# A change to a kernel

A Trainium2 kernel in raw Bass. Each change is traced through the code before it is run; then its result is given, and at the end why.

## The inputs

From the reference program:

~~~python
kernel_name = 'mk_perceiver_d1_seqx_r8_1e815f'
~~~

The reference program's inputs, by name, type and shape:

~~~text
x: float32 [64, 32, 128]
ctx_1024: float32 [64, 257, 128]
mask_Bx1xSxS2_ik1: int32 [64, 1, 32, 257]
L0_xattn_w_out: float32 [128, 128]
L0_xattn_b_out: float32 [128]
L0_attn_Wq: float32 [128, 128]
L0_attn_bq: float32 [128]
L0_attn_Wk: float32 [128, 128]
L0_attn_bk: float32 [128]
L0_attn_Wv: float32 [128, 128]
L0_attn_bv: float32 [128]
L0_attn_Wo: float32 [128, 128]
L0_attn_norm_w: float32 [8]
L0_ffn_Wr: float32 [128, 8]
L0_ffn_W1: float32 [8, 128, 512]
L0_ffn_b1: float32 [8, 512]
L0_ffn_W2: float32 [8, 512, 128]
L0_ffn_b2: float32 [8, 128]
~~~

## The kernel

This version passes the check below. Parts that the changes do not touch are left out, as marked.

~~~python
import concourse.bass as bass
from concourse import mybir
from contextlib import ExitStack
import numpy as np
B, S, D = 64, 32, 128
SK = 257
H, DH = 16, 8
# ... lines 8 to 14 stand in the diff
ETF = 6
LN_EPS = 1e-5
RMS_EPS = float(np.finfo(np.float32).eps)
XSCALE = float(np.float32(1.0) / np.sqrt(np.float32(D)))
BIG = 1.0035028776097996e22
CONST_PARTS = [("ident", P), ("head16", H), ("head4", 4), ("hsame", 32), ("causal", S), ("cos", DH), ("sin", DH),
               ("before", P), ("ones", P), ("pick", GB * P), ("diag16", 16), ("tileno", ET), ("rev", E), ("fill", NT)]
# ... lines 22 to 57 left out
def perceiver_block(nc, x, ctx, mask, w_out_t, b_out, wqkv_t, bqkv, wo_t, norm_w, wr, w1, b1, w2, b2, consts, out, xs_dram, ys_dram):
# ... lines 59 to 61 left out
    AX = mybir.AxisListType
    ds = bass.ds
    stack = ExitStack()
    with stack:
        def sb(name, shape, dt=fp32):
            return stack.enter_context(nc.sbuf_tensor(name, shape, dt))
        def sem(name):
            return stack.enter_context(nc.semaphore(name))
        def after(eng, s, value):
            if isinstance(value, int) and value <= 0:
                return
            eng.wait_ge(s, value)
        C = sb("C", [P, CONST_N])
        def const(name, rows=P):
            lo, hi = CONST_AT[name]
            return C[0:rows, lo:hi]
        ident = const("ident")
        X = sb("X", [P, NT, D])
        XB = sb("XB", [P, NT, D])
        bout_bc = sb("bout_bc", [P, D])
        wout_sb = sb("wout_sb", [P, D])
# ... lines 83 to 89 stand in the diff
        pick_bf = sb("pick_bf", [P, GB, P], bf16)
        area = [sb(f"area{k}", [P, 4096]) for k in range(2)]
        KN, PN = GB * SK, 4 * (SK + 1)
        attn_area = sb("attn_area", [P, 2 * KN + 2 * PN])
        V = [area[1][:, 2048 + 1024 * u:3072 + 1024 * u].rearrange("p (k b d) -> p k b d", k=2, b=GB) for u in range(2)]
# ... lines 95 to 99 left out
        QB = [area[0][:, 2048 * u:2048 * (u + 1)].rearrange("p (b h q) -> p b h q", b=GB, h=H) for u in range(2)]
# ... lines 101 to 106 left out
        PLS = sb("PLS", [16, P])
        VLX = sb("VLX", [16, GB, P])
        PT = [[area[1][:, 1024 * k + 512 * v:1024 * k + 512 * v + 512] for v in range(2)] for k in range(2)]
        OSB = sb("OSB", [P, 512])
# ... lines 111 to 122 stand in the diff
        QS = [attn_area[:, GB * H * S * u:GB * H * S * (u + 1)].rearrange("p (b n) -> p b n", b=GB) for u in range(2)]
        PS = [sb(f"PS{u}", [P, H * S]) for u in range(2)]
        PM = [sb(f"PM{u}", [P, H * S]) for u in range(2)]
        OM2 = [sb(f"OM2{u}", [P, 4, P]) for u in range(2)]
# ... lines 127 to 148 left out
        R = stack.enter_context(nc.psum_tensor("R", [P, 4, 512], fp32))
        T, O, M = ([stack.enter_context(nc.psum_tensor(f"T{k}", [P, 512], fp32)) for k in range(2)],
                   stack.enter_context(nc.psum_tensor("O", [P, 512], fp32)),
                   stack.enter_context(nc.psum_tensor("M", [P, 512], fp32)))
        c_in = sem("c_in"); x_in = sem("x_in"); kl_in = sem("kl_in"); vl_in = sem("vl_in"); w_in = sem("w_in"); wb_in = sem("wb_in")
        moe_in = sem("moe_in")
        v_in = [[sem(f"v_in{h}{u}") for u in range(2)] for h in range(2)]
        mk_in = [sem(f"mk_in{u}") for u in range(2)]
        ln_st = sem("ln_st"); ln_a = sem("ln_a"); ln_b = sem("ln_b"); ln_c = sem("ln_c"); ln_var = sem("ln_var"); ln_eps = sem("ln_eps"); ln_pow = sem("ln_pow"); ln_rs = sem("ln_rs")
        mh_set = sem("mh_set"); xb_ready = sem("xb_ready"); pk_ready = sem("pk_ready")
        ktl_tr = sem("ktl_tr"); ktl_all = sem("ktl_all")
        rows_done = sem("rows_done"); max_done = sem("max_done"); exp_done = sem("exp_done")
        tr0 = sem("tr0"); tr1 = sem("tr1"); ev0 = sem("ev0"); ev1 = sem("ev1"); pv_done = sem("pv_done")
        mb_ready = sem("mb_ready"); xh_ready = sem("xh_ready"); ktl_ready = sem("ktl_ready")
        kt_tr = sem("kt_tr"); kt_ready = sem("kt_ready"); qt_tr = sem("qt_tr"); qt_ready = sem("qt_ready"); qb_ready = sem("qb_ready")
        plc = sem("plc"); plt = sem("plt"); pl_ready = sem("pl_ready"); vlx_ready = sem("vlx_ready"); left_done = sem("left_done")
        rz_done = sem("rz_done"); a_ready = sem("a_ready"); zm_done = sem("zm_done"); osb_ready = sem("osb_ready"); om_ready = sem("om_ready")
# ... lines 166 to 172 stand in the diff
        y2_done = sem("y2_done"); x2_done = sem("x2_done")
        xm_ready = sem("xm_ready"); xm_tr = sem("xm_tr"); xmt_ready = sem("xmt_ready"); lg_done = sem("lg_done"); lg_tiles = sem("lg_tiles")
        dve_step = sem("dve_step"); le_in = sem("le_in"); le_ready = sem("le_ready"); oh_ready = sem("oh_ready"); cnt_done = sem("cnt_done"); slot_ready = sem("slot_ready"); te_ready = sem("te_ready")
        scattered = sem("scattered"); xc_ready = sem("xc_ready"); xs_in0 = sem("xs_in0"); xs_in1 = sem("xs_in1")
        xs_tr = sem("xs_tr"); xst_ready = sem("xst_ready"); up_done = sem("up_done"); hb_ready = sem("hb_ready"); hg_ready = sem("hg_ready")
        ht_tr = sem("ht_tr"); ht_ready = sem("ht_ready"); down_done = sem("down_done"); ys_ready = sem("ys_ready"); ys_out = sem("ys_out")
        yg_in = [sem(f"yg_in{t}") for t in range(NT)]; res_ready = sem("res_ready"); out_sent = sem("out_sent")
        block = stack.enter_context(nc.Block())
        def tiles(eng, body, count=NT):
            body(0, 0)
            body(1, 1)
            with eng.Fori(1, count // 2) as i:
                body(2 * i, 0)
                body(2 * i + 1, 1)
            if count % 2:
                body(count - 1, 0)
        def attention_stages(eng, body):
# ... lines 190 to 198 left out
            body(NT, 0, cur=False)
            body(NT + 1, 1, cur=False, mid=False)
            body(NT + 2, 0, cur=False, mid=False)
        def expert_stages(eng, body):
            def stage(j, u):
                if isinstance(j, int):
                    body(j, u, j < ET, 1 <= j <= ET, 2 <= j <= ET + 1, j >= 3)
                else:
                    body(j, u, True, True, True, True)
            for j in range(ETF):
                stage(j, j % 2)
            with eng.Fori(ETF // 2, ET // 2) as i:
                stage(2 * i, 0)
                stage(2 * i + 1, 1)
# ... lines 213 to 225 stand in the diff
        def _(sp):
            sp.dma_start(C[:, :], consts).then_inc(c_in, 16)
            sp.dma_start(X[:, :, :], x.rearrange("(t b) q d -> (b q) t d", b=GB)).then_inc(x_in, 16)
            sp.dma_start(kl_rows[:, :], ctx[:, SK - 1, :]).then_inc(kl_in, 16)
            def rows_of(v, n):
                return v.rearrange("(a n) -> a n", a=1).broadcast_to([P, n])
            def group(G, u, cur, nxt, prev):
                if nxt:
                    w = 1 - u
                    after(sp, mb_ready, G)
                    sp.dma_start(MK[w][:, :], mask[ds(4 * (G + 1), GB), 0, :, :].rearrange("b q k -> (b q) k")).then_inc(mk_in[w], 16)
                    for half in range(2):
                        after(sp, pv_done, 4 * G - 2 + 2 * half)
                        src = ctx[ds(4 * (G + 1) + 2 * half, 2), :, :]
# ... lines 240 to 242 left out
                if isinstance(G, int) and G == -1:
                    sp.dma_start(bout_bc[:, :], b_out.rearrange("(a n) -> a n", a=1).broadcast_to([P, D])).then_inc(wb_in, 16)
                    sp.dma_start(wout_sb[:, :], w_out_t).then_inc(w_in, 16)
                    sp.dma_start(wqkv_sb[:, :], wqkv_t).then_inc(bw_in, 16)
                    sp.dma_start(wo_sb[:, :], wo_t).then_inc(bw_in, 16)
                    sp.dma_start(bqkv_bc[:, :], rows_of(bqkv, 3 * D)).then_inc(bw_in, 16)
                    sp.dma_start(nw_bc[:, :], rows_of(norm_w, DH)).then_inc(bw_in, 16)
                    sp.dma_start(wr_sb[:, :], wr).then_inc(bw_in, 16)
# ... lines 251 to 253 left out
                    sp.dma_start(xs_dram.rearrange("(j p) d -> p j d", p=P), zrow[:, :].rearrange("p (a d) -> p a d", a=1).broadcast_to([P, ET, D])).then_inc(xs_zero, 16)
                    for b in range(GB):
                        sp.dma_start(VLR[4 * b:4 * b + 4, :, :],
                                     ctx.rearrange("(t b) k d -> b k t d", b=GB)[b:b + 1, SK - 1, :, :].broadcast_to([4, NT, D])).then_inc(vl_in, 16)
# ... lines 258 to 272 left out
        @block.vector
        def _(dve):
            def ln_stats(r):
# ... lines 276 to 292 stand in the diff
            dve.wait_ge(c_in, 16)
            nc.vector.tensor_copy(pick_bf[:, :, :], const("pick").rearrange("p (b n) -> p b n", b=GB)).then_inc(pk_ready, 1)
            dve.wait_ge(ktl_tr, 1)
            nc.vector.tensor_copy(KTL[:, :], T[0][:, 0:B]).then_inc(ktl_all, 1)
            dve.wait_ge(ktl_all, 1)
            nc.vector.tensor_tensor(XB[:, :, :], X[:, :, :], bout_bc[:, :].rearrange("p (a d) -> p a d", a=1).broadcast_to([P, NT, D]), ALU.add).then_inc(xb_ready, 1)
# ... lines 299 to 304 stand in the diff
                        for pair in range(2):
# ... lines 306 to 316 stand in the diff
                        nc.vector.tensor_copy(PT[1][(s + 1) % 2][:, :], T[1][:, :]).then_inc(ev1, 1)
                    if s == 0 and nxt:
                        after(dve, rows_done, 16 * G)
                        dve.wait_ge(mk_in[w], 8 * (G + 3 - w))
                        nc.vector.tensor_scalar(MB[w][:, :], MK[w][:, :], 0.0, -BIG, ALU.is_equal, ALU.mult).then_inc(mb_ready, 1)
                        nc.vector.tensor_copy(KT[w][:, :, SK - 1], KTL[:, ds(4 * (G + 1), GB)]).then_inc(ktl_ready, 1)
# ... lines 323 to 328 stand in the diff
                        dve.wait_ge(plt, G)
# ... lines 330 to 335 stand in the diff
                    if s == 1 and nxt:
                        dve.wait_ge(qt_tr, G + 2)
                        after(dve, qb_ready, 4 * (G + 1))
                        nc.vector.tensor_copy(QT[:, :], M[:, P:2 * P]).then_inc(qt_ready, 1)
                    if s == 2 and prev:
                        dve.wait_ge(zm_done, G)
                        dve.wait_ge(osb_ready, G)
# ... lines 343 to 393 stand in the diff
                    dve.wait_ge(z_done, t - 2)
                    after(dve, y2_done, t - 4)
                    nc.vector.tensor_tensor(OM2[v][:, :, :].rearrange("p h (b q) -> p b h q", b=GB), R[:, :, 0:P].rearrange("p b (h q) -> p b h q", h=4),
                                            const("head4").rearrange("p (a h c) -> p a h c", a=1, c=1).broadcast_to([P, GB, 4, S]), ALU.mult).then_inc(om2_ready, 1)
                if cur:
                    dve.wait_ge(kq_ready, t + 1)
                    after(dve, s_done, t - 1)
                    for b in (2, 3):
                        nc.vector.tensor_tensor(QS[u][:, b, :].rearrange("p (h q) -> p h q", h=H),
                                                KQ[u][:, P + b * S:P + (b + 1) * S].rearrange("p (a q) -> p a q", a=1).broadcast_to([P, H, S]),
                                                const("head16").rearrange("p (h a) -> p h a", a=1).broadcast_to([P, H, S]), ALU.mult).then_inc(qsd_ready, 1)
                if mid:
                    dve.wait_ge(ps_ready, t)
                    after(dve, z_done, t - 2)
                    nc.vector.tensor_tensor(PM[v][:, :].rearrange("p (h q) -> p h q", q=S), PS[v][:, :].rearrange("p (h q) -> p h q", q=S),
                                            const("causal").rearrange("p (a q) -> p a q", a=1).broadcast_to([P, 16, S]), ALU.mult).then_inc(pm_ready, 1)
                if end:
                    dve.wait_ge(y2_done, t - 2)
                    nc.vector.tensor_tensor(X[:, one(t - 3), :], M[:, 0:D].rearrange("p (a d) -> p a d", a=1), XB[:, one(t - 3), :], ALU.add).then_inc(x2_done, 1)
                    dve.wait_ge(x2_done, t - 2)
                    nc.vector.bn_stats(stats[:, one(t - 3), :], X[:, one(t - 3), :]).then_inc(ln_st, 1)
# ... lines 415 to 424 stand in the diff
            def step(ins):
                count[0] += 1
                ins.then_inc(dve_step, 1)
                dve.wait_ge(dve_step, count[0])
            TT, TS, RED = nc.vector.tensor_tensor, nc.vector.tensor_scalar, nc.vector.tensor_reduce
            def per_e(v):
                return v[:, :].rearrange("p (t a) -> p t a", a=1).broadcast_to([P, NT, E])
            dve.wait_ge(lg_done, NT)
            step(nc.vector.tensor_copy(LG[:, :, :], O[:, 0:NT * E].rearrange("p (t e) -> p t e", e=E)))
            step(RED(r1[:, :], LG[:, :, :], AX.X, ALU.max))
            TT(LE[:, :, :], LG[:, :, :], per_e(r1), ALU.subtract).then_inc(le_in, 1)
            dve.wait_ge(le_ready, 1)
            step(RED(r2[:, :], LP[:, :, :], AX.X, ALU.add))
            step(nc.vector.reciprocal(r1[:, :], r2[:, :]))
# ... lines 439 to 445 left out
            nc.vector.tensor_copy(SL[:, :, :], M[:, 0:NT * E].rearrange("p (t e) -> p t e", e=E)).then_inc(dve_step, 1)
# ... lines 447 to 477 left out
            def expert(j, u, cur, up, turn, down):
                v = 1 - u
                if up:
# ... lines 481 to 483 left out
                    nc.vector.tensor_tensor(HB[v][:, :].rearrange("p (a f) -> p a f", a=1), R[:, v:v + 1, :], B1[:, one(e), :], ALU.add).then_inc(hb_ready, 1)
                if down:
                    e = dve.value_load(te[0:1, one(j - 3)], min_val=0, max_val=E - 1)
                    dve.wait_ge(down_done, j - 2)
                    nc.vector.tensor_tensor(YS[:, one(j - 3), :], (O, M)[v][:, 0:D].rearrange("p (a d) -> p a d", a=1), B2[:, one(e), :], ALU.add).then_inc(ys_ready, 1)
            expert_stages(dve, expert)
            for t in range(NT):
                dve.wait_ge(yg_in[t], 16)
                nc.vector.scalar_tensor_tensor(YG[:, t, :], YG[:, t, :], pmax[:, t:t + 1], X[:, t, :], ALU.mult, ALU.add).then_inc(res_ready, 1)
        @block.scalar
        def _(act):
            def group(G, u, cur, nxt, prev):
                w = 1 - u
                for s in range(GB):
                    n = 4 * G + s
                    if s == 2 and prev:
                        act.wait_ge(left_done, G)
                        nc.scalar.activation(OSB[:, :], O[:, :], ACT.Copy).then_inc(osb_ready, 1)
                    if cur:
                        after(act, tr1, n - 1)
                        after(act, plc, n - 1)
                        for g in range(4):
                            act.wait_ge(max_done, 2 * n + g // 2 + 1)
                            nc.scalar.activation(PR[s % 2][:, g, 0:SK], R[:, g, 0:SK], ACT.Exp, bias=NM[s % 2][:, g:g + 1],
                                                 accum_out=ZS[u][:, 4 * s + g:4 * s + g + 1]).then_inc(exp_done, 1)
                    if (cur if s else prev):
                        act.wait_ge(tr0, n)
                        after(act, pv_done, n - 2)
                        nc.scalar.activation(PT[0][(s + 1) % 2][:, :], T[0][:, :], ACT.Copy).then_inc(ev0, 1)
                    if s == 0 and cur:
                        act.wait_ge(kt_tr, 2 * G + 2)
                        nc.scalar.activation(KT[u][:, 2:4, 0:2 * P], M[:, :].rearrange("p (b k) -> p b k", b=2), ACT.Copy).then_inc(kt_ready, 1)
                    if s == 3 and nxt:
# ... lines 517 to 532 stand in the diff
                    act.wait_ge(qk_tr, t + 1)
                    after(act, s_done, t - 1)
                    nc.scalar.activation(KQ[u][:, :], O[:, 0:2 * P], ACT.Copy).then_inc(kq_ready, 1)
                if mid:
                    after(act, z_done, t - 2)
                    nc.scalar.activation(VS[v][:, :].rearrange("p (a d) -> p a d", a=1), QKV[:, one(t - 1), 2 * D:3 * D], ACT.Copy).then_inc(vs_ready, 1)
                    act.wait_ge(s_done, t)
                    after(act, pm_ready, t - 2)
                    nc.scalar.activation(PS[v][:, :], T[v][:, :], ACT.Square, scale=1.0 / DH).then_inc(ps_ready, 1)
            attention_stages(act, attend)
            def router_in(t, u):
                act.wait_ge(xm_tr, t + 1)
                after(act, lg_done, t - 1)
                nc.scalar.activation(XNT[u][:, :], T[u][:, 0:P], ACT.Copy).then_inc(xmt_ready, 1)
# ... lines 547 to 549 left out
            def expert(j, u, cur, up, turn, down):
                v = 1 - u
                if cur:
                    act.wait_ge(xs_tr, j + 1)
                    after(act, up_done, j - 1)
                    nc.scalar.activation(XST[u][:, :], T[u][:, 0:P], ACT.Copy).then_inc(xst_ready, 1)
# ... lines 556 to 559 left out
                if turn:
                    act.wait_ge(ht_tr, j - 1)
                    after(act, down_done, j - 3)
                    nc.scalar.activation(HT[u][:, :, :], R[:, 2 + u, :].rearrange("p (c n) -> p c n", c=FC), ACT.Copy).then_inc(ht_ready, 1)
            expert_stages(act, expert)
        @block.gpsimd
        def _(pool):
            nc.gpsimd.memset(zrow[:, :], 0.0).then_inc(zr_set, 1)
# ... lines 568 to 574 stand in the diff
            pool.wait_ge(vl_in, 64)
            def group(G, u, cur, nxt, prev):
                w = 1 - u
                for s in range(GB):
                    n = 4 * G + s
                    if cur:
                        pool.wait_ge(exp_done, 4 * n + 4)
                        nc.gpsimd.tensor_tensor(PLG[u][:, 4 * s:4 * s + 4], PR[s % 2][:, :, SK - 1], const("ones")[:, 0:4], ALU.mult).then_inc(plc, 1)
                    if s == 0 and prev:
                        nc.gpsimd.tensor_tensor(VLX[:, :, :].rearrange("p b (g c) -> p b g c", g=4),
# ... lines 585 to 590 stand in the diff
                            after(pool, rows_done, 16 * G)
                        for b in (2 * s - 4, 2 * s - 3):
                            nc.gpsimd.tensor_tensor(QB[w][:, b, :, :],
# ... lines 594 to 622 stand in the diff
                    for b in (0, 1):
                        nc.gpsimd.tensor_tensor(QS[u][:, b, :].rearrange("p (h q) -> p h q", h=H),
# ... lines 625 to 632 stand in the diff
                nc.gpsimd.indirect_dma_start(xs_dram, bass.IndirectOffsetOnAxis(ap=slot[:, t:t + 1].bitcast(u32), axis=0), XB[:, t, :], None).then_inc(scattered, 16)
            pool.wait_ge(xs_in0, 16)
            def expert(j, u, cur, up, turn, down):
                if cur:
                    if isinstance(j, int) and j == ETF - 1:
                        pool.wait_ge(xs_in1, 16)
                    after(pool, xs_tr, j - 1)
                    nc.gpsimd.tensor_tensor(XC[u][:, :].rearrange("p (a d) -> p a d", a=1), XS[:, one(j), :],
                                            const("ones").rearrange("p (a d) -> p a d", a=1), ALU.mult).then_inc(xc_ready, 1)
# ... lines 642 to 646 left out
        def _(pe):
            pe.wait_ge(c_in, 16)
            pe.wait_ge(kl_in, 16)
            nc.tensor.transpose(T[0][:, 0:B], kl_rows[:, :], ident[0:B, 0:B]).then_inc(ktl_tr, 1)
# ... lines 651 to 653 left out
            def group(G, u, cur, nxt, prev):
                w = 1 - u
                for s in range(GB):
                    n = 4 * G + s
                    if cur:
# ... lines 659 to 661 left out
                        if s in (0, 2):
                            pe.wait_ge(kt_ready, 2 * G + 1 + s // 2)
                        pe.wait_ge(qb_ready, n + 1)
                        for g in range(4):
                            after(pe, exp_done, 4 * n - 3 + g)
                            nc.tensor.matmul(R[:, g, 0:SK], QB[u][:, s, 4 * g:4 * g + 4, :], KT[u][:, s, :], start=True, stop=False)
                            nc.tensor.matmul(R[:, g, 0:SK], pick_bf[:, s, :], MB[u][:, :], start=False, stop=True).then_inc(rows_done, 1)
# ... lines 669 to 688 left out
                    if s == 0 and cur:
                        pe.wait_ge(v_in[1][u], 16 * (G + 2 - u))
                        for b in range(2):
                            for kt in range(2):
                                last = nc.tensor.transpose(M[:, (2 * b + kt) * P:(2 * b + kt + 1) * P], V[u][:, kt, b + 2, :], ident)
                        last.then_inc(kt_tr, 1)
                    if s == 3 and nxt:
                        after(pe, x1_done, G)
                        if not prev:
                            pe.wait_ge(qt_ready, G + 2)
                        pe.wait_ge(v_in[0][w], 16 * (G + 3 - w))
                        for b in range(2):
                            for kt in range(2):
# ... lines 702 to 707 stand in the diff
                            pe.wait_ge(x1_done, G - 1)
# ... lines 709 to 714 stand in the diff
                    if s == 2 and prev:
# ... lines 716 to 721 stand in the diff
                    if (cur if s >= 2 else prev):
                        pe.wait_ge(ev0, n - 1)
                        pe.wait_ge(ev1, n - 1)
                        if s == 2 and prev:
# ... lines 726 to 728 left out
                        for kt in range(2):
                            for g in range(4):
                                last = nc.tensor.matmul(O[32 * g:32 * g + 32, b * P:(b + 1) * P], vv[:, kt, b, 32 * g:32 * g + 32],
# ... lines 732 to 756 stand in the diff
                if mid:
                    pe.wait_ge(kq_ready, t)
                    after(pe, ps_ready, t - 2)
                    pe.wait_ge(qsd_ready, 2 * t)
                    pe.wait_ge(qsp_ready, 2 * t)
                    for b in range(GB):
                        last = nc.tensor.matmul(T[v][32 * b:32 * b + 32, :], KQ[v][:, 32 * b:32 * b + 32], QS[v][:, b, :], start=True, stop=True)
                    last.then_inc(s_done, 1)
                zs = (isinstance(t, int) and 2 <= t <= NT + 1) or not isinstance(t, int)
# ... lines 766 to 771 left out
                if end:
                    for h in range(4):
                        last = nc.tensor.matmul(M[:, 0:D], OM2[v][:, h, :], wo_sb[:, :], start=(h == 0), stop=(h == 3))
                    last.then_inc(y2_done, 1)
                if zs:
                    for b in range(GB):
                        for g in range(4):
                            last = nc.tensor.matmul(R[32 * g:32 * g + 32, b, 0:P], VS[u][32 * b:32 * b + 32, 32 * g:32 * g + 32],
# ... lines 780 to 782 left out
            def logits(t, u):
                pe.wait_ge(xmt_ready, t + 1)
                nc.tensor.matmul(O[:, ds(E * t, E)], XNT[u][:, :], wr_sb[:, :], start=True, stop=True).then_inc(lg_done, 1)
# ... lines 786 to 792 stand in the diff
            logits(NT - 1, 1)
            pe.wait_ge(oh_ready, 1)
            onehot = OH[:, :, :].rearrange("p t e -> p (t e)")
            nc.tensor.matmul(M[:, 0:NT * E], const("before"), onehot, start=True, stop=True)
            nc.tensor.matmul(T[0][:, 0:NT * E], const("ones"), onehot, start=True, stop=True).then_inc(cnt_done, 1)
            pe.wait_ge(wexp_in, 96)
            pe.wait_ge(te_ready, 1)
            def expert(j, u, cur, up, turn, down):
                v = 1 - u
                if cur:
                    pe.wait_ge(xc_ready, j + 1)
                    after(pe, xst_ready, j - 1)
                    nc.tensor.transpose(T[u][:, 0:P], XC[u][:, :], ident).then_inc(xs_tr, 1)
                if up:
# ... lines 807 to 809 left out
                    nc.tensor.matmul(R[:, v, :], XST[v][:, :], W1S[:, one(e), :], start=True, stop=True).then_inc(up_done, 1)
# ... lines 811 to 852 left out
~~~

## The check

Each version is built for the chip and then run in the instruction-level simulator with its race detector on. The run must end, and the outputs must be finite and agree with the reference within bounds. A version can fail by a data race, a semaphore race, a deadlock, NaN or inf, wrong values, a read of memory that it has not written, or a refusal by the build. The simulator fills memory that was never written with NaN and refuses most reads of bytes that still belong to an earlier tile.

## Change 1, to the kernel above

~~~diff
--- before.py
+++ after.py
@@ -8,7 +8,6 @@
 P = 128
 GB = P // S
 NT = B // GB
-TC = 4
 E, F = 8, 512
 FC = F // P
 ET = (B * S) // P + E - 1
@@ -83,7 +82,7 @@
         stats = sb("stats", [P, NT, 6])
         s1 = sb("s1", [P, NT]); s2 = sb("s2", [P, NT]); s3 = sb("s3", [P, NT]); s4 = sb("s4", [P, NT]); s5 = sb("s5", [P, NT])
         mean = sb("mean", [P, NT]); var = sb("var", [P, NT]); rstd = sb("rstd", [P, NT])
-        mhalf = sb("mhalf", [P, NT])
+        mhalf = sb("mhalf", [P, 2 * H])
         kl_rows = sb("kl_rows", [B, D])
         KTL = sb("KTL", [P, B])
         VLR = sb("VLR", [16, NT, D])
@@ -111,12 +110,11 @@
         OM = sb("OM", [P, 4, P])
         wqkv_sb = sb("wqkv_sb", [P, 3 * D]); bqkv_bc = sb("bqkv_bc", [P, 3 * D]); wo_sb = sb("wo_sb", [P, D]); nw_bc = sb("nw_bc", [P, DH])
         cosw = sb("cosw", [P, DH]); sinw = sb("sinw", [P, DH])
-        XN = [sb(f"XN{u}", [P, D]) for u in range(2)]
+        XN = sb("XN", [P, D]); XM = [sb(f"XM{u}", [P, D]) for u in range(2)]
         XNT = [sb(f"XNT{u}", [P, P]) for u in range(2)]
         QKV = sb("QKV", [P, NT, 3 * D])
-        SQ = area[0][:, :].rearrange("p (t n) -> p t n", t=NT)
-        QKC = area[1][:, :].rearrange("p (t n) -> p t n", t=NT)
-        MS = sb("MS", [P, NT * 2 * H]); RN = sb("RN", [P, NT * 2 * H]); RT = sb("RT", [P, NT * 2 * H])
+        SQ = sb("SQ", [P, 2 * D]); QKC = sb("QKC", [P, 2 * D]); SN = sb("SN", [P, 2 * D])
+        MQ = sb("MQ", [P, 2 * H]); MS = sb("MS", [P, 2 * H]); RN = sb("RN", [P, 2 * H])
         QKR = [sb(f"QKR{u}", [P, 2 * D]) for u in range(2)]
         VS = [sb(f"VS{u}", [P, D]) for u in range(2)]
         KQ = [sb(f"KQ{u}", [P, 2 * P]) for u in range(2)]
@@ -166,7 +164,7 @@
         y_done = sem("y_done"); x1_done = sem("x1_done")
         bw_in = sem("bw_in"); wexp_in = sem("wexp_in"); zr_set = sem("zr_set"); xs_zero = sem("xs_zero"); cw_ready = sem("cw_ready")
         xn_ready = sem("xn_ready"); xn_tr = sem("xn_tr"); xnt_ready = sem("xnt_ready"); qkv_done = sem("qkv_done"); qkv_ready = sem("qkv_ready"); xr_ready = sem("xr_ready")
-        sq_ready = sem("sq_ready"); ms_sum = sem("ms_sum"); ms_ready = sem("ms_ready"); rt_ready = sem("rt_ready"); rn_step = sem("rn_step"); qkn_ready = sem("qkn_ready")
+        sq_ready = sem("sq_ready"); ms_sum = sem("ms_sum"); ms_ready = sem("ms_ready"); rn_ready = sem("rn_ready"); rot_ready = sem("rot_ready"); qkn_ready = sem("qkn_ready")
         sin_ready = sem("sin_ready"); cos_ready = sem("cos_ready")
         qkr_ready = sem("qkr_ready"); vs_ready = sem("vs_ready"); qk_tr = sem("qk_tr"); kq_ready = sem("kq_ready"); qsd_ready = sem("qsd_ready"); qsp_ready = sem("qsp_ready")
         s_done = sem("s_done"); ps_ready = sem("ps_ready"); pm_ready = sem("pm_ready"); z_done = sem("z_done"); om2_ready = sem("om2_ready")
@@ -213,13 +211,17 @@
             for j in range(ET // 2 * 2, ET + 3):
                 stage(j, j % 2)
         def groups(eng, body):
-            body(-1, 1, False, True, False)
-            body(0, 0, True, True, False)
-            with eng.Fori(0, (NT - 2) // 2) as i:
-                body(2 * i + 1, 1, True, True, True)
-                body(2 * i + 2, 0, True, True, True)
-            body(NT - 1, 1, True, False, True)
-            body(NT, 0, False, False, True)
+            def stage(G):
+                body(G, G % 2, 0 <= G < NT, -1 <= G < NT - 1, 1 <= G <= NT)
+            for G in range(-1, 5):
+                stage(G)
+            with eng.Fori(0, (NT - 6) // 2) as i:
+                body(2 * i + 5, 1, True, True, True)
+                body(2 * i + 6, 0, True, True, True)
+            for G in range(NT - 1, NT + 4):
+                stage(G)
+        def behind(G, lag):
+            return not isinstance(G, int) or 0 <= G - lag < NT
         def one(expr):
             return ds(expr, 1)
         @block.sync
@@ -276,17 +278,19 @@
                 if r == 0:
                     for t in range(NT):
                         nc.vector.bn_stats(stats[:, t, :], X[:, t, :]).then_inc(ln_st, 1)
-                dve.wait_ge(ln_st, NT * (r + 1))
-                me, ve, mo, vo = (stats[:, :, k] for k in (1, 2, 4, 5))
-                nc.vector.tensor_tensor(s1[:, :], me, mo, ALU.add).then_inc(ln_a, 1)
-                nc.vector.tensor_tensor(s2[:, :], me, mo, ALU.subtract).then_inc(ln_a, 1)
-                nc.vector.tensor_tensor(s3[:, :], ve, vo, ALU.add).then_inc(ln_a, 1)
-                dve.wait_ge(ln_a, 3 * (r + 1))
-                nc.vector.tensor_scalar(mean[:, :], s1[:, :], 0.5, None, ALU.mult).then_inc(ln_b, 1)
-                nc.vector.tensor_tensor(s4[:, :], s2[:, :], s2[:, :], ALU.mult).then_inc(ln_b, 1)
-                nc.vector.tensor_scalar(s5[:, :], s3[:, :], 1.0 / D, LN_EPS, ALU.mult, ALU.add).then_inc(ln_b, 1)
-                dve.wait_ge(ln_b, 3 * (r + 1))
-                nc.vector.scalar_tensor_tensor(var[:, :], s4[:, :], 0.25, s5[:, :], ALU.mult, ALU.add).then_inc(ln_var, 1)
+                ln_moments(ds(0, NT), NT * (r + 1), 0 if r == 0 else NT + 1)
+            def ln_moments(t, seen, before):
+                dve.wait_ge(ln_st, seen)
+                me, ve, mo, vo = (stats[:, t, k] for k in (1, 2, 4, 5))
+                nc.vector.tensor_tensor(s1[:, t], me, mo, ALU.add).then_inc(ln_a, 1)
+                nc.vector.tensor_tensor(s2[:, t], me, mo, ALU.subtract).then_inc(ln_a, 1)
+                nc.vector.tensor_tensor(s3[:, t], ve, vo, ALU.add).then_inc(ln_a, 1)
+                dve.wait_ge(ln_a, 3 * before + 3)
+                nc.vector.tensor_scalar(mean[:, t], s1[:, t], 0.5, None, ALU.mult).then_inc(ln_b, 1)
+                nc.vector.tensor_tensor(s4[:, t], s2[:, t], s2[:, t], ALU.mult).then_inc(ln_b, 1)
+                nc.vector.tensor_scalar(s5[:, t], s3[:, t], 1.0 / D, LN_EPS, ALU.mult, ALU.add).then_inc(ln_b, 1)
+                dve.wait_ge(ln_b, 3 * before + 3)
+                nc.vector.scalar_tensor_tensor(var[:, t], s4[:, t], 0.25, s5[:, t], ALU.mult, ALU.add).then_inc(ln_var, 1)
             dve.wait_ge(x_in, 16)
             ln_stats(0)
             dve.wait_ge(wb_in, 16)
@@ -299,6 +303,11 @@
             dve.wait_ge(ln_rs, 1)
             def group(G, u, cur, nxt, prev):
                 w = 1 - u
+                if isinstance(G, int) and G == 2:
+                    dve.wait_ge(bw_in, 80)
+                    nc.vector.tensor_tensor(cosw[:, :], const("cos"), nw_bc[:, :], ALU.mult).then_inc(cw_ready, 1)
+                    nc.vector.tensor_tensor(sinw[:, :], const("sin"), nw_bc[:, :], ALU.mult).then_inc(cw_ready, 1)
+                    dve.wait_ge(cw_ready, 2)
                 for s in range(GB):
                     n = 4 * G + s
                     if cur:
@@ -306,11 +315,15 @@
                             dve.wait_ge(rows_done, 4 * n + 2 * pair + 2)
                             nc.vector.tensor_reduce(NM[s % 2][:, 2 * pair:2 * pair + 2], R[:, 2 * pair:2 * pair + 2, 0:SK],
                                                     AX.X, ALU.max, negate=True).then_inc(max_done, 1)
+                    if s == 1 and behind(G, 3):
+                        dve.wait_ge(qkv_done, G - 2)
+                        nc.vector.tensor_tensor(QKV[:, one(G - 3), :], M[:, 0:3 * D].rearrange("p (a n) -> p a n", a=1), bqkv_bc[:, :].rearrange("p (a n) -> p a n", a=1), ALU.add).then_inc(qkv_ready, 1)
                     if s == 3 and prev:
                         dve.wait_ge(y_done, G)
                         nc.vector.tensor_tensor(X[:, one(G - 1), :], M[:, 0:D].rearrange("p (a d) -> p a d", a=1), XB[:, one(G - 1), :], ALU.add).then_inc(x1_done, 1)
                         dve.wait_ge(x1_done, G)
                         nc.vector.bn_stats(stats[:, one(G - 1), :], X[:, one(G - 1), :]).then_inc(ln_st, 1)
+                        ln_moments(one(G - 1), NT + G, G)
                     if (cur if s else prev):
                         dve.wait_ge(tr1, n)
                         after(dve, pv_done, n - 2)
@@ -323,6 +336,32 @@
                         after(dve, qt_tr, G + 1)
                         nc.vector.tensor_scalar(XH[:, :], X[:, one(G + 1), :], mean[:, one(G + 1)], rstd[:, one(G + 1)],
                                                 ALU.subtract, ALU.mult).then_inc(xh_ready, 1)
+                    if s == 0 and behind(G, 2):
+                        dve.wait_ge(ln_rs, G)
+                        nc.vector.tensor_scalar(XN[:, :], X[:, one(G - 2), :], mean[:, one(G - 2)], rstd[:, one(G - 2)], ALU.subtract, ALU.mult).then_inc(xn_ready, 1)
+                        dve.wait_ge(xn_ready, G - 1)
+                        nc.vector.tensor_tensor(XB[:, one(G - 2), :], X[:, one(G - 2), :], XN[:, :].rearrange("p (a d) -> p a d", a=1), ALU.add).then_inc(xr_ready, 1)
+                    if s == 0 and behind(G, 4):
+                        dve.wait_ge(rn_ready, G - 3)
+                        after(dve, sin_ready, G - 4)
+                        qk = QKV[:, one(G - 4), 0:2 * D].rearrange("p a (n d) -> p (a n) d", d=DH)
+                        qkc = QKC[:, :].rearrange("p (n d) -> p n d", d=DH)
+                        nc.vector.tensor_tensor(qkc, qk, RN[:, :].rearrange("p (n a) -> p n a", a=1).broadcast_to([P, 2 * H, DH]), ALU.mult).then_inc(qkn_ready, 1)
+                        dve.wait_ge(qkn_ready, G - 3)
+                        nc.vector.tensor_tensor(qk, qkc, cosw[:, :].rearrange("p (a d) -> p a d", a=1).broadcast_to([P, 2 * H, DH]), ALU.mult).then_inc(cos_ready, 1)
+                    if s == 2 and behind(G, 4):
+                        dve.wait_ge(sin_ready, G - 3)
+                        dve.wait_ge(cos_ready, G - 3)
+                        qk = QKV[:, one(G - 4), 0:2 * D].rearrange("p a (n two) -> p a n two", two=2)
+                        sn = SN[:, :].rearrange("p (a n two) -> p a n two", a=1, two=2)
+                        for odd in range(2):
+                            nc.vector.tensor_tensor(qk[:, :, :, odd], qk[:, :, :, odd], sn[:, :, :, 1 - odd], ALU.add).then_inc(rot_ready, 1)
+                    if s == 2 and behind(G, 3):
+                        dve.wait_ge(sq_ready, G - 2)
+                        nc.vector.tensor_reduce(MQ[:, :], SQ[:, :].rearrange("p (n d) -> p n d", d=DH), AX.X, ALU.add).then_inc(ms_sum, 1)
+                        dve.wait_ge(ms_sum, G - 2)
+                        after(dve, rn_ready, G - 3)
+                        nc.vector.tensor_scalar(MS[:, :], MQ[:, :], 1.0 / DH, RMS_EPS, ALU.mult, ALU.add).then_inc(ms_ready, 1)
                     if s == 1 and prev:
                         dve.wait_ge(exp_done, 16 * G)
                         nc.vector.reciprocal(RZ[:, :], ZS[w][:, :]).then_inc(rz_done, 1)
@@ -330,6 +369,11 @@
                         if nxt:
                             dve.wait_ge(qt_tr, G + 2)
                         nc.vector.tensor_copy(PLS[:, :], M[0:16, 0:P]).then_inc(pl_ready, 1)
+                    if s == 1 and behind(G, 2):
+                        dve.wait_ge(xn_tr, G - 1)
+                        after(dve, qkv_done, G - 2)
+                        nc.vector.tensor_copy(XNT[0][:, :], M[:, 2 * P:3 * P]).then_inc(xnt_ready, 1)
+                    if s == 1 and prev:
                         dve.wait_ge(rz_done, G)
                         nc.vector.tensor_tensor(A[:, :, :], RZ[:, :].rearrange("p (n a) -> p n a", a=1).broadcast_to([P, 16, 32]),
                                                 const("hsame").rearrange("p (a n) -> p a n", a=1).broadcast_to([P, 16, 32]), ALU.mult).then_inc(a_ready, 1)
@@ -343,51 +387,6 @@
                         nc.vector.tensor_tensor(OM[:, :, :].rearrange("p h (b q) -> p b h q", b=GB), OSB[:, :].rearrange("p (b h q) -> p b h q", b=GB, h=4),
                                                 M[:, :].rearrange("p (b h q) -> p b h q", b=GB, h=4), ALU.mult).then_inc(om_ready, 1)
             groups(dve, group)
-            dve.wait_ge(x1_done, NT)
-            ln_stats(1)
-            dve.wait_ge(ln_rs, 2)
-            dve.wait_ge(bw_in, 80)
-            nc.vector.tensor_tensor(cosw[:, :], const("cos"), nw_bc[:, :], ALU.mult).then_inc(cw_ready, 1)
-            nc.vector.tensor_tensor(sinw[:, :], const("sin"), nw_bc[:, :], ALU.mult).then_inc(cw_ready, 1)
-            def project_in(t, u):
-                after(dve, xn_tr, t - 1)
-                nc.vector.tensor_scalar(XN[u][:, :], X[:, one(t), :], mean[:, one(t)], rstd[:, one(t)], ALU.subtract, ALU.mult).then_inc(xn_ready, 1)
-                dve.wait_ge(xn_ready, t + 1)
-                nc.vector.tensor_tensor(XB[:, one(t), :], X[:, one(t), :], XN[u][:, :].rearrange("p (a d) -> p a d", a=1), ALU.add).then_inc(xr_ready, 1)
-                if not (isinstance(t, int) and t < 2):
-                    projected(t - 2, u)
-            def projected(t, u):
-                dve.wait_ge(qkv_done, t + 1)
-                nc.vector.tensor_tensor(QKV[:, one(t), :], R[:, u:u + 1, 0:3 * D], bqkv_bc[:, :].rearrange("p (a n) -> p a n", a=1), ALU.add).then_inc(qkv_ready, 1)
-            tiles(dve, project_in)
-            projected(NT - 2, 0)
-            projected(NT - 1, 1)
-            hd = "p (n d) -> p n d"
-            for c in range(NT // TC):
-                dve.wait_ge(sq_ready, c + 1)
-                nc.vector.tensor_reduce(RN[:, TC * 2 * H * c:TC * 2 * H * (c + 1)], SQ[:, TC * c:TC * (c + 1), :].rearrange("p t n -> p (t n)").rearrange(hd, d=DH), AX.X, ALU.add).then_inc(ms_sum, 1)
-            dve.wait_ge(ms_sum, NT // TC)
-            nc.vector.tensor_scalar(MS[:, :], RN[:, :], 1.0 / DH, RMS_EPS, ALU.mult, ALU.add).then_inc(ms_ready, 1)
-            dve.wait_ge(rt_ready, 1)
-            nc.vector.reciprocal(RN[:, :], RT[:, :]).then_inc(rn_step, 1)
-            dve.wait_ge(rn_step, 1)
-            nc.vector.tensor_tensor(RT[:, :], RN[:, :], RN[:, :], ALU.mult).then_inc(rn_step, 1)
-            dve.wait_ge(rn_step, 2)
-            nc.vector.tensor_tensor(RT[:, :], RT[:, :], MS[:, :], ALU.mult).then_inc(rn_step, 1)
-            dve.wait_ge(rn_step, 3)
-            nc.vector.tensor_scalar(RT[:, :], RT[:, :], -0.5, 1.5, ALU.mult, ALU.add).then_inc(rn_step, 1)
-            dve.wait_ge(rn_step, 4)
-            nc.vector.tensor_tensor(RN[:, :], RN[:, :], RT[:, :], ALU.mult).then_inc(rn_step, 1)
-            dve.wait_ge(rn_step, 5)
-            for c in range(NT // TC):
-                nc.vector.tensor_tensor(QKC[:, TC * c:TC * (c + 1), :].rearrange("p t (n d) -> p t n d", d=DH),
-                                        QKV[:, TC * c:TC * (c + 1), 0:2 * D].rearrange("p t (n d) -> p t n d", d=DH),
-                                        RN[:, 2 * H * TC * c:2 * H * TC * (c + 1)].rearrange("p (t n a) -> p t n a", t=TC, a=1).broadcast_to([P, TC, 2 * H, DH]),
-                                        ALU.mult).then_inc(qkn_ready, 1)
-                dve.wait_ge(qkn_ready, c + 1)
-                nc.vector.tensor_tensor(QKV[:, TC * c:TC * (c + 1), 0:2 * D].rearrange("p t (n d) -> p t n d", d=DH),
-                                        QKC[:, TC * c:TC * (c + 1), :].rearrange("p t (n d) -> p t n d", d=DH),
-                                        cosw[:, :].rearrange("p (a b d) -> p a b d", a=1, b=1).broadcast_to([P, TC, 2 * H, DH]), ALU.mult).then_inc(cos_ready, 1)
             def attend(t, u, first=False, cur=True, mid=True, end=True):
                 v = 1 - u
                 if end:
@@ -415,10 +414,10 @@
             attention_stages(dve, attend)
             dve.wait_ge(x2_done, NT)
             ln_stats(2)
-            dve.wait_ge(ln_rs, 3)
+            dve.wait_ge(ln_rs, NT + 2)
             def routed_in(t, u):
                 after(dve, xm_tr, t - 1)
-                nc.vector.tensor_scalar(XN[u][:, :], X[:, one(t), :], mean[:, one(t)], rstd[:, one(t)], ALU.subtract, ALU.mult).then_inc(xm_ready, 1)
+                nc.vector.tensor_scalar(XM[u][:, :], X[:, one(t), :], mean[:, one(t)], rstd[:, one(t)], ALU.subtract, ALU.mult).then_inc(xm_ready, 1)
                 nc.vector.tensor_scalar(XB[:, one(t), :], X[:, one(t), :], mean[:, one(t)], rstd[:, one(t)], ALU.subtract, ALU.mult).then_inc(xm_ready, 1)
             tiles(dve, routed_in)
             count = [0]
@@ -517,16 +516,6 @@
                         act.wait_ge(kt_tr, 2 * G + 3)
                         nc.scalar.activation(KT[w][:, 0:2, 0:2 * P], M[:, :].rearrange("p (b k) -> p b k", b=2), ACT.Copy).then_inc(kt_ready, 1)
             groups(act, group)
-            def transposed(t, u):
-                act.wait_ge(xn_tr, t + 1)
-                after(act, qkv_done, t - 1)
-                nc.scalar.activation(XNT[u][:, :], T[u][:, 0:P], ACT.Copy).then_inc(xnt_ready, 1)
-            tiles(act, transposed)
-            for c in range(NT // TC):
-                act.wait_ge(qkv_ready, TC * (c + 1))
-                nc.scalar.activation(SQ[:, TC * c:TC * (c + 1), :], QKV[:, TC * c:TC * (c + 1), 0:2 * D], ACT.Square).then_inc(sq_ready, 1)
-            act.wait_ge(ms_ready, 1)
-            nc.scalar.activation(RT[:, :], MS[:, :], ACT.Sqrt).then_inc(rt_ready, 1)
             def attend(t, u, first=False, cur=True, mid=True, end=True):
                 v = 1 - u
                 if cur:
@@ -568,7 +557,7 @@
             nc.gpsimd.memset(mhalf[:, :], -0.5).then_inc(mh_set, 1)
             pool.wait_ge(mh_set, 1)
             pool.wait_ge(ln_var, 1)
-            nc.gpsimd.tensor_tensor(s4[:, :], var[:, :], mhalf[:, :], ALU.pow).then_inc(ln_pow, 1)
+            nc.gpsimd.tensor_tensor(s4[:, :], var[:, :], mhalf[:, 0:NT], ALU.pow).then_inc(ln_pow, 1)
             pool.wait_ge(ln_pow, 1)
             nc.gpsimd.tensor_scalar(rstd[:, :], s4[:, :], XSCALE, None, ALU.mult).then_inc(ln_rs, 1)
             pool.wait_ge(c_in, 16)
@@ -585,6 +574,15 @@
                                                 VLR[:, one(G - 1), :].rearrange("p a (g c) -> p a g c", g=4).broadcast_to([16, GB, 4, 32]),
                                                 const("diag16", 16).rearrange("p (b g a) -> p b g a", b=GB, a=1).broadcast_to([16, GB, 4, 32]),
                                                 ALU.mult).then_inc(vlx_ready, 1)
+                    if s == 0 and behind(G, 4):
+                        pool.wait_ge(qkn_ready, G - 3)
+                        after(pool, rot_ready, 2 * (G - 4))
+                        nc.gpsimd.tensor_tensor(SN[:, :].rearrange("p (n d) -> p n d", d=DH), QKC[:, :].rearrange("p (n d) -> p n d", d=DH),
+                                                sinw[:, :].rearrange("p (a d) -> p a d", a=1).broadcast_to([P, 2 * H, DH]), ALU.mult).then_inc(sin_ready, 1)
+                    if s == 1 and behind(G, 3):
+                        pool.wait_ge(qkv_ready, G - 2)
+                        after(pool, ms_sum, G - 3)
+                        nc.gpsimd.tensor_tensor(SQ[:, :].rearrange("p (a n) -> p a n", a=1), QKV[:, one(G - 3), 0:2 * D], QKV[:, one(G - 3), 0:2 * D], ALU.mult).then_inc(sq_ready, 1)
                     if s >= 2 and nxt:
                         if s == 2:
                             pool.wait_ge(qt_ready, G + 2)
@@ -594,29 +592,24 @@
                                                     QT[:, b * S:(b + 1) * S].rearrange("p (a q) -> p a q", a=1).broadcast_to([P, H, S]),
                                                     const("head16").rearrange("p (h a) -> p h a", a=1).broadcast_to([P, H, S]),
                                                     ALU.mult).then_inc(qb_ready, 1)
+                if prev:
+                    pool.wait_ge(ln_var, G + 1)
+                    nc.gpsimd.tensor_tensor(rstd[:, one(G - 1)], var[:, one(G - 1)], mhalf[:, 0:1], ALU.pow).then_inc(ln_rs, 1)
+                if behind(G, 3):
+                    pool.wait_ge(ms_ready, G - 2)
+                    after(pool, qkn_ready, G - 3)
+                    nc.gpsimd.tensor_tensor(RN[:, :], MS[:, :], mhalf[:, :], ALU.pow).then_inc(rn_ready, 1)
             groups(pool, group)
-            pool.wait_ge(ln_var, 2)
-            nc.gpsimd.tensor_tensor(rstd[:, :], var[:, :], mhalf[:, :], ALU.pow).then_inc(ln_rs, 1)
-            pool.wait_ge(cw_ready, 2)
-            flat = "p t (n d) -> p (t n) d"
-            for c in range(NT // TC):
-                pool.wait_ge(qkn_ready, c + 1)
-                nc.gpsimd.tensor_tensor(SQ[:, TC * c:TC * (c + 1), :].rearrange(flat, d=DH), QKC[:, TC * c:TC * (c + 1), :].rearrange(flat, d=DH),
-                                        sinw[:, :].rearrange("p (a d) -> p a d", a=1).broadcast_to([P, TC * 2 * H, DH]), ALU.mult).then_inc(sin_ready, 1)
-            pool.wait_ge(sin_ready, NT // TC)
-            pool.wait_ge(cos_ready, NT // TC)
-            def rotate(t, u):
+            pool.wait_ge(rot_ready, 2 * NT)
+            def rotated(t, u):
                 after(pool, qk_tr, t - 1)
-                r = QKR[u][:, :].rearrange("p (a n two) -> p a n two", a=1, two=2)
-                c = QKV[:, one(t), 0:2 * D].rearrange("p a (n two) -> p a n two", two=2)
-                sn = SQ[:, one(t), :].rearrange("p a (n two) -> p a n two", two=2)
-                for odd in range(2):
-                    nc.gpsimd.tensor_tensor(r[:, :, :, odd], c[:, :, :, odd], sn[:, :, :, 1 - odd], ALU.add).then_inc(qkr_ready, 1)
+                nc.gpsimd.tensor_tensor(QKR[u][:, :].rearrange("p (a n) -> p a n", a=1), QKV[:, one(t), 0:2 * D],
+                                        const("ones")[:, 0:1].rearrange("p (a n) -> p a n", a=1).broadcast_to([P, 1, 2 * D]), ALU.mult).then_inc(qkr_ready, 1)
             def attend(t, u, first=False, cur=True, mid=True, end=True):
                 if first:
-                    rotate(0, 0)
+                    rotated(0, 0)
                 if cur and not (isinstance(t, int) and t == NT - 1):
-                    rotate(t + 1, 1 - u)
+                    rotated(t + 1, 1 - u)
                 if cur:
                     pool.wait_ge(kq_ready, t + 1)
                     after(pool, s_done, t - 1)
@@ -625,8 +618,8 @@
                                                 KQ[u][:, P + b * S:P + (b + 1) * S].rearrange("p (a q) -> p a q", a=1).broadcast_to([P, H, S]),
                                                 const("head16").rearrange("p (h a) -> p h a", a=1).broadcast_to([P, H, S]), ALU.mult).then_inc(qsp_ready, 1)
             attention_stages(pool, attend)
-            pool.wait_ge(ln_var, 3)
-            nc.gpsimd.tensor_tensor(rstd[:, :], var[:, :], mhalf[:, :], ALU.pow).then_inc(ln_rs, 1)
+            pool.wait_ge(ln_var, NT + 2)
+            nc.gpsimd.tensor_tensor(rstd[:, :], var[:, :], mhalf[:, 0:NT], ALU.pow).then_inc(ln_rs, 1)
             pool.wait_ge(xs_zero, 16)
             pool.wait_ge(slot_ready, 1)
             for t in range(NT):
@@ -702,6 +695,8 @@
                                 last = nc.tensor.transpose(M[:, (2 * b + kt) * P:(2 * b + kt + 1) * P], V[w][:, kt, b, :], ident)
                         last.then_inc(kt_tr, 1)
                     if s == 1:
+                        if behind(G, 3):
+                            pe.wait_ge(qkv_ready, G - 2)
                         if cur:
                             pe.wait_ge(kt_ready, 2 * G + 2)
                         elif prev:
@@ -709,6 +704,9 @@
                     if s == 1 and nxt:
                         pe.wait_ge(xh_ready, G + 2)
                         nc.tensor.transpose(M[:, P:2 * P], XH[:, :], ident).then_inc(qt_tr, 1)
+                    if s == 1 and behind(G, 2):
+                        pe.wait_ge(xn_ready, G - 1)
+                        nc.tensor.transpose(M[:, 2 * P:3 * P], XN[:, :], ident).then_inc(xn_tr, 1)
                     if s == 1 and prev:
                         pe.wait_ge(plc, 4 * G)
                         nc.tensor.transpose(M[0:16, 0:P], PLG[w][:, :], ident).then_inc(plt, 1)
@@ -716,6 +714,8 @@
                         pe.wait_ge(a_ready, G)
                         if nxt:
                             pe.wait_ge(qt_ready, G + 2)
+                        if behind(G, 2):
+                            pe.wait_ge(xnt_ready, G - 1)
                         for b in range(GB):
                             last = nc.tensor.transpose(M[:, b * P:(b + 1) * P], A[:, 4 * b:4 * b + 4, :], ident)
                         last.then_inc(zm_done, 1)
@@ -732,25 +732,20 @@
                                                         PT[kt][s % 2][:, g * P:(g + 1) * P], start=(b == 0 and kt == 0), stop=False,
                                                         skip_group_check=True)
                         last.then_inc(pv_done, 1)
+                    if s == 0 and behind(G, 3):
+                        if isinstance(G, int) and G == 3:
+                            pe.wait_ge(bw_in, 80)
+                        pe.wait_ge(xnt_ready, G - 2)
+                        if cur:
+                            pe.wait_ge(kt_ready, 2 * G + 2)
+                        elif prev:
+                            pe.wait_ge(x1_done, G - 1)
+                        nc.tensor.matmul(M[:, 0:3 * D], XNT[0][:, :], wqkv_sb[:, :], start=True, stop=True).then_inc(qkv_done, 1)
             groups(pe, group)
-            pe.wait_ge(bw_in, 80)
-            def project_out(t, u):
-                pe.wait_ge(xnt_ready, t + 1)
-                after(pe, qkv_ready, t - 1)
-                nc.tensor.matmul(R[:, u, 0:3 * D], XNT[u][:, :], wqkv_sb[:, :], start=True, stop=True).then_inc(qkv_done, 1)
-            def project(t, u):
-                pe.wait_ge(xn_ready, t + 1)
-                after(pe, xnt_ready, t - 1)
-                nc.tensor.transpose(T[u][:, 0:P], XN[u][:, :], ident).then_inc(xn_tr, 1)
-                if not (isinstance(t, int) and t == 0):
-                    project_out(t - 1, 1 - u)
-            tiles(pe, project)
-            project_out(NT - 1, 1)
-            pe.wait_ge(qkv_ready, NT)
             def attend(t, u, first=False, cur=True, mid=True, end=True):
                 v = 1 - u
                 if cur:
-                    pe.wait_ge(qkr_ready, 2 * (t + 1))
+                    pe.wait_ge(qkr_ready, t + 1)
                     after(pe, kq_ready, t)
                     nc.tensor.transpose(O[:, 0:P], QKR[u][:, D:2 * D], ident)
                     nc.tensor.transpose(O[:, P:2 * P], QKR[u][:, 0:D], ident).then_inc(qk_tr, 1)
@@ -786,7 +781,7 @@
             def route(t, u):
                 pe.wait_ge(xm_ready, 2 * t + 1)
                 after(pe, xmt_ready, t - 1)
-                nc.tensor.transpose(T[u][:, 0:P], XN[u][:, :], ident).then_inc(xm_tr, 1)
+                nc.tensor.transpose(T[u][:, 0:P], XM[u][:, :], ident).then_inc(xm_tr, 1)
                 if not (isinstance(t, int) and t == 0):
                     logits(t - 1, 1 - u)
             tiles(pe, route)
~~~

### Trace

1. The hunks in order.
 - `TC` goes.
 - `mhalf` grows from NT=16 to 32 columns.
 - `XN` becomes one buffer, `XM` is new. `SQ`, `QKC` leave `area`; `SN`, `MQ` are new and `MS`, `RN` shrink.
 - Semaphores: `rn_ready`, `rot_ready` replace `rt_ready`, `rn_step`.
 - `groups` now runs G = -1..19; `behind(G, lag)` is added.
 - DVE: `ln_moments` per tile, then the QKV projection, RMS norm and rotary work inside the groups at lags 2, 3 and 4; the old loops after the groups go.
 - ACT: `transposed`, the squares and the Sqrt go.
 - Pool: `SN`, `SQ`, per-tile `rstd` and `RN` enter the groups; `rotated` is a copy.
 - PE: the XN transpose goes to M[:, 256:384] and the projection to M[:, 0:384]; one wait on `qkr_ready` changes.

2. Group schedule. NT = 64/4 = 16. Integers -1..4, then a loop of (16-6)/2 = 5 trips giving 5..14, then 15..19. Parity: 2i+5 is called with u=1, 2i+6 with u=0, and 15 % 2 = 1. In the loop every flag is true, and G-4 runs 1..10, so `behind` returning True is right. G=16 has only prev; G=17, 18, 19 have cur, nxt and prev all false, leaving only lagged work. The schedule itself closes.

3. Layer-norm counts. Does `ln_moments` wait on the right totals? `ln_stats(0)` gives ln_a=3, ln_b=3, ln_var=1. Group G waits ln_a >= 3G+3: G=1 gives 6, G=16 gives 51. The last call has before = 17, giving 54. `ln_st`: 16, then 16+G, then 48 = NT*3. `ln_var` after the groups is 17, then 18 = NT+2. `ln_rs` is 1, then G+1 from Pool at the end of group G, then 18. DVE's `ln_rs >= G` in group G is met by Pool's group G-1; at G=2 that is 2, from group 1. Closed.

4. Could Pool's tail waits form a cycle? `ln_var >= G+1` comes from DVE s==3 of the same group, and `ms_ready >= G-2` from DVE s==2. Pool has already issued its `QB` work for that group. DVE's `rn_ready >= G-3` in group G comes from Pool's group G-1. No printed cycle.

5. Reuse of the single buffers.
 - `XN`: rewritten in group G after DVE itself waited `xn_tr >= G-2` in group G-1. Ordered.
 - `XNT[0]`: rewritten after `qkv_done >= G-2`, the projection of group G s==0. Ordered.
 - `SQ`: after `ms_sum >= G-3`. `MS`: after `rn_ready >= G-3`. `RN`: after `qkn_ready >= G-3`.
 - `QKC`: after `sin_ready >= G-4`, with the cosine product waiting on `qkn_ready`. `SN`: after `rot_ready >= 2(G-4)`.
 - `cosw`, `sinw`: written at G=2; Pool's first read at G=4 follows `qkn_ready`, which DVE raises after `cw_ready >= 2`.
 These close on their own waits.

6. Legality. Pool touches only SBUF, `SQ`, `QKV`, `SN`, `MS`, `RN`, `var` and `rstd` among it. The matmul output M[:, 0:384] is 1536 bytes, inside a 2 KiB bank. `XM` has two slots and `routed_in` keeps its `xm_tr` wait. `qkr_ready` is now raised once per tile and PE waits t+1. Closed.

7. Bank M at s==1. PE waits `qkv_ready >= G-2`, then issues the XH, XN and PLG transposes. Does DVE read M while a later transpose writes it? DVE's `PLS` copy waits `plt`, the last of the three, and `qt_ready` and `xnt_ready` gate the A transposes at s==2. At G=17 only the XN transpose exists and DVE waits `xn_tr >= 16`. Closed.

8. Bank M at s==0, a middle trip G=8. The projection waits `kt_ready >= 18`, ACT's copy of the transposes in M at s==0. Those transposes follow the s==3 ones of G=7, which waited `x1_done >= 7`. DVE reads M under `qkv_done` and PE waits for `qkv_ready` before its next write. Ordered.

9. Bank M at s==0, the last trips.
 - G=16: cur false, prev true, so `pe.wait_ge(x1_done, G - 1)` asks for 15, from DVE's group 15. Right.
 - G=17: `behind(17, 3)` is 14, true. Neither `if cur` nor `elif prev` applies, so only `pe.wait_ge(xnt_ready, G - 2)` = 15 remains. What else in M is outstanding? In group 16, DVE at s==3 does `dve.wait_ge(y_done, G)` and reads `M[:, 0:D]` into X[:, 15], raising `x1_done` to 16.

10. Does `xnt_ready >= 15` imply that read? The XNT copy in group G raises the count to G-1, so 15 comes from group 16 at s==1. On DVE that is before s==3 of group 16, so the wait can be met with the x1 read still to come.

11. Does another PE wait cover it? `after(pe, x1_done, G)` is under `s == 3 and nxt`, false at 16. The PV matmuls at s==2, 3 need cur, false at 16. The s==1 waits of G=16, among them `qkv_ready >= 14` and `x1_done >= 15`, do not cover it. At G=17 s==1, `xn_ready >= 16` would imply it, but that comes after the projection of s==0. Lines 669 to 688, where the y matmul probably stands, are left out; the old code needed no `x1_done >= 16` wait in them, because its PE work after the groups began behind `xn_ready`, which DVE raised after `x1_done >= NT`.

12. Consequence. PE finishes the group 16 y matmul into M, raises `y_done` = 16, and can at once issue `nc.tensor.matmul(M[:, 0:3 * D], ... start=True ...)` for G=17. DVE starts its read of M[:, 0:128] on the same `y_done`. The Trainium skill's PSUM page says TensorE writing and VectorE reading one bank and quadrant at once is a collision, to be guarded by semaphores per bank. Nothing printed orders the two. X[:, 15] could also receive projection values.

13. Remaining trips. G=18: M was last read by DVE for `XNT` (count 16, waited as `xnt_ready >= 16`) and for `qkv_ready` 15, waited at s==1 of G=17. G=19 has lag 3 = 16, so no projection. The later attention stage enters behind `rot_ready >= 32`, which follows all of it.

14. Weighing. The counts, single buffers and steady-state handovers close. The uncovered access is the G=17 projection against DVE's group 16 x1 read: the guard has arms for cur and prev but none for the first drain group. It does not depend on a rare schedule, since the ordering edge is missing in the printed code. Wrong values are the secondary effect. The forecast is a data race on bank M; a wait in the left-out PE lines is the main way this could be mistaken.

Verdict before the run: it fails with a data race (chance of passing: 10 in 100).

### Result

The version failed with a data race.

~~~text
PsumBankConflict: PSUM bank conflict (core 0): DVE READ(M) and the earlier PE WRITE(M) both use PSUM bank 7, partitions 0-31, and nothing orders them: the earlier instruction is PE instruction #1919 and engine DVE is only synchronized with PE instructions through #1918.
Prior Instruction I-4782 :  PE Matmult wait:S[xnt_ready]>=15 out=[dt.float32@M_set:[[512, 128], [1, 384]]] in=[dt.float32@wqkv_sb_set:[[384, 128], [1, 384]], dt.float32@XNT0_set:[[128, 128], [1, 128]]] start_tensor_calc=True stop_tensor_calc=True tile_size=(128, 128) tile_position=(0, 0)  update:S[qkv_done]++1
Current Instruction I-1157 : DVE TensorTensor wait:S[y_done]>=16 out=[dt.float32@X_set+1920:[[2048, 128], [1, 128]]] in=[dt.float32@M_set:[[512, 128], [1, 128]], dt.float32@XB_set+1920:[[2048, 128], [1, 128]]] op=AluOpType.add  update:S[x1_done]++1
~~~

## Trying a fix

Steps 9 to 12 found this fault. PE #1919, the projection waiting `xnt_ready` >= 15, is group 17's; DVE's `y_done` >= 16 reaches only #1918. Group 17 needs `x1_done` >= 16. Group 18 must also ask for 16, because `G - 1` would be 17 and never arrive.

~~~diff
--- before.py
+++ after.py
@@ -739,6 +739,6 @@
                         if cur:
                             pe.wait_ge(kt_ready, 2 * G + 2)
-                        elif prev:
-                            pe.wait_ge(x1_done, G - 1)
+                        else:
+                            pe.wait_ge(x1_done, min(G - 1, NT))
                         nc.tensor.matmul(M[:, 0:3 * D], XNT[0][:, :], wqkv_sb[:, :], start=True, stop=True).then_inc(qkv_done, 1)
             groups(pe, group)
~~~

The waits become 15, 16 and 16 in groups 16, 17 and 18, where `G` is an integer; loop trips still take `cur`. DVE raises the sixteenth `x1_done` after a `y_done` that PE issued before group 17, so no cycle appears. The later s == 1 transpose is already ordered by `qkv_ready` >= 15, raised after the x1 read. A second fault hidden in left-out lines is the remaining risk, and a small one. Chance of passing: 88 in 100.

The patched version passed the check.

The pass confirms the added wait and that it brings no deadlock; the patched version was not run on a chip. The patch cures the fault and keeps every part of the change. It gives up only the start of the group 17 projection before the x1 read ends. In group 18 the wait is already met. That PE issues the last y matmul before group 17 rests on left-out lines, and the pass bears it out.

## Why change 1 failed

A wait chosen by stage flags protects a bank only in the trips where a flag is set. Before the change, PE's first work after the groups waited on `xn_ready`, which DVE raised after `dve.wait_ge(x1_done, NT)`, so the last x1 read was always finished.

On a chip. The failing version could also go wrong there (not run): the Trainium skill's PSUM page says TensorE writing and VectorE reading one bank and quadrant at once raises `PSUM_COLLISION`, with mostly wrong data read. Projection values could also overwrite the y result first.

The trace in hindsight. The forecast was right, and steps 9 to 12, which decided it, hold. Step 11 rested partly on left-out lines 669 to 688, and step 12 on the y matmul being issued before the projection. The result settles the doubt of step 14: nothing in the left-out lines orders the pair. The wrong values that step 12 feared in X[:, 15] were not seen in the run; they would come from the same missing edge, which the patched version supplies.

To carry over. When work is moved into a pipelined loop at a lag and the loop gains drain trips, recount in each drain trip what still orders the last reader of each shared buffer or PSUM bank before its next writer, because waits chosen by stage flags can vanish there.
